# A change to a kernel

A Trainium2 kernel in raw Bass. Each change is traced through the code before it is run; then its result is given, and at the end why.

## The inputs

From the reference program:

~~~python
kernel_name = 'mk_hybrid_d1_jaxref_r8_7d6f32'
~~~

The reference program's inputs, by name, type and shape:

~~~text
L0_attn_a_x: float32 [8, 512, 128]
L0_attn_a_gamma: float32 [128]
L0_attn_a_beta: float32 [128]
L0_attn_a_W_in: float32 [128, 512]
L0_attn_a_W_conv: float32 [256, 4]
L0_attn_a_b_conv: float32 [256]
L0_attn_a_W_x: float32 [256, 40]
L0_attn_a_W_dt: float32 [8, 256]
L0_attn_a_b_dt: float32 [256]
L0_attn_a_A_log: float32 [256, 16]
L0_attn_a_Dskip: float32 [256]
L0_attn_a_W_out: float32 [256, 128]
L0_attn_b_W1: float32 [128, 512]
L0_attn_b_b1: float32 [512]
L0_attn_b_W2: float32 [128, 512]
L0_attn_b_b2: float32 [512]
L0_attn_b_Wz: float32 [512, 512]
L0_attn_b_bz: float32 [512]
L0_attn_b_Wh: float32 [512, 512]
L0_attn_b_bh: float32 [512]
L0_attn_b_Wo: float32 [512, 128]
L0_attn_b_bo: float32 [128]
L0_ffn_w_up: float32 [512, 128]
L0_ffn_w_down: float32 [128, 512]
~~~

## The kernel

This version passes the check below. Parts that the changes do not touch are left out, as marked.

~~~python
from contextlib import ExitStack
import concourse.bass as bass
from concourse import mybir
F32 = mybir.dt.float32
F32R = mybir.dt.float32r
ALU = mybir.AluOpType
ACT = mybir.ActivationFunctionType
AX_X = mybir.AxisListType.X
P = 128
ROWS, SEQ, D = 8, 512, 128
TILES = SEQ // P
INNER = 256
HALVES = INNER // P
STATE = 16
TAPS = 4
RANK = 8
FF = 512
FB = FF // P
LN_EPS = 1e-5
RMS_EPS = 1e-8
SCAN = 4
BACK = SCAN + STATE
SLOTS = BACK + 4
GATE_SLOTS, KEEP_SLOTS, NEW_SLOTS = (4, 6, 9, 14), (5, 7, 10, 15), (5, 7, 12, 16)
LAG = {"a": 1, "b": 2, "c": 3}
FIRST_FULL = 3
ROUNDS = ROWS + 3
BANKS = (["c.up1", "a.norm1", "c.up3", "a.up1", "a.up3", "b.h0", "b.h1", "a.sumsq", "a.down",
          "c.sumsq", "c.down", "a.norm2", "a.in0", "a.in2", "a.in4", "a.in6", "b.norm3"],
         ["c.up0", "c.up2", "a.up0", "a.up2", "b.z0", "b.z1", "b.z2", "b.h2", "b.z3", "b.h3",
          "b.out", "a.in1", "a.in3", "a.in5", "a.in7"])
WORK_BANK = {p: k for k in range(2) for p in BANKS[k]}
def mark(i, product):
    def there(r):
        return [p for p in BANKS[WORK_BANK[product]] if LAG[p[0]] <= r < LAG[p[0]] + ROWS]
    if isinstance(i, int):
        return sum(len(there(r)) for r in range(i)) + there(i).index(product) + 1
    every = there(FIRST_FULL)
    before = sum(len(there(r)) for r in range(FIRST_FULL))
    return (i - FIRST_FULL) * len(every) + before + every.index(product) + 1
def build(nc, x, gamma, beta, W_in, W_conv, b_conv, W_x, W_dt, b_dt, A_log, Dskip, W_out,
          W1, b1, W2, b2, Wz, bz, Wh, bh, Wo, bo, w_up, w_down, out):
    ctx = ExitStack()
    with ctx:
        def sb(name, shape, dt=F32):
            return ctx.enter_context(nc.sbuf_tensor(name, shape, dt))
        def sem(name):
            return ctx.enter_context(nc.semaphore(name))
        def flat(a):
            return a.rearrange("p a b -> p (a b)")
        ident = sb("ident", [P, P])
        ones = sb("ones", [P, P])
        minus_half = sb("minus_half", [P, 8])
        plus_half = sb("plus_half", [P, 8])
        pick = sb("pick", [P, 2 * STATE], F32R)
        gamma_c, beta_c = sb("gamma_c", [P, 1]), sb("beta_c", [P, 1])
        taps_c = sb("taps_c", [P, HALVES, TAPS])
        b_conv_c, b_dt_c = sb("b_conv_c", [P, HALVES]), sb("b_dt_c", [P, HALVES])
# ... lines 59 to 100 left out
        NORMS = (1, 2, 3)
# ... lines 102 to 107 left out
        n_tok = sb("n_tok", [P, TILES, D])
# ... lines 109 to 132 left out
        def pb(name, shape):
            return ctx.enter_context(nc.psum_tensor(name, shape, F32))
# ... lines 135 to 178 left out
        def wait(eng, s, value):
            if not (isinstance(value, int) and value == 0):
                eng.wait_ge(s, value)
        def full(eng, i, p):
            wait(eng, s_full[WORK_BANK[p]], mark(i, p))
        def evacuated(eng, i, p):
            wait(eng, s_evac[WORK_BANK[p]], mark(i, p))
        def bank_free(eng, i, p):
            wait(eng, s_evac[WORK_BANK[p]], mark(i, p) - 1)
        def work_of(p):
            return work[WORK_BANK[p]]
        def made(p):
            return s_full[WORK_BANK[p]], 1
        def emptied(p):
            return s_evac[WORK_BANK[p]], 1
        def cols(j):
            return slice(j * P, (j + 1) * P)
        def rounds(eng, pre, mix, a, b, c, extra, late=None):
            def one(i, parts):
                for s in range(SLOTS):
                    if "p" in parts:
                        pre(i + 1, s)
                    if "m" in parts:
                        mix(i, s)
                    if "a" in parts:
                        a(i, i - 1, s)
                    if "c" in parts:
                        c(i, i - 3, s)
                    if "b" in parts:
                        b(i, i - 2, s)
                    if late is not None and "m" in parts:
                        late(i, s)
                    if extra is not None and isinstance(i, int) and i >= 0:
                        extra(i, s)
            one(-1, "p")
            one(0, "pm")
            one(1, "pma")
            one(2, "pmab")
            with eng.Fori(FIRST_FULL, ROWS - 1) as i:
                one(i, "pmabc")
            one(ROWS - 1, "mabc")
            one(ROWS, "abc")
            one(ROWS + 1, "bc")
            one(ROWS + 2, "c")
        block = ctx.enter_context(nc.Block())
        W_MIX, W_TAIL = 16 * (9 + 2 + 4), 16 * (9 + TILES)
        @block.sync
        def _(sp):
            def load_x(b):
                wait(sp, s_htok, b)
                wait(sp, s_base, b)
                sp.dma_start(x_tok[:, :, :], x[bass.ds(b, 1), :, :].rearrange("a (j p) d -> (a p) j d", p=P)
                             ).then_inc(s_x_in, 16)
            def store(i, t):
                evacuated(sp, i, "c.down")
                sp.dma_start(out[bass.ds(t, 1), :, :].rearrange("a (j p) d -> (a p) j d", p=P), out_tok[:, :, :]
                             ).then_inc(s_out, 16)
# ... lines 236 to 276 left out
        def _(pool):
# ... lines 278 to 295 left out
                    pool.tensor_tensor(wzh_lo[:, k, :], wzh_f[:, k, :], wzh_hi[:, k, :].bitcast(F32), ALU.subtract
                                       ).then_inc(s_lozh, 1)
            def mix_root(b):
                pool.wait_ge(s_mvv, b + 1)
                pool.tensor_tensor(flat(m_root[:, :, :]), flat(m_vv[:, :, :]), minus_half[:, :], ALU.pow
                                   ).then_inc(s_mroot, 1)
            def mix_base(b):
                pool.wait_ge(s_mgs, 2 * b + 2)
                wait(pool, s_x1, b)
                pool.sem_inc(s_passed)
                for j in range(TILES):
                    last = pool.tensor_scalar(base_tok[:, j, :], x_tok[:, j, :], m_gain[:, j:j + 1],
                                              m_shift[:, j:j + 1], ALU.mult, ALU.add)
                last.then_inc(s_base, 1)
            def mix_h_lo(b):
                pool.wait_ge(s_hhi, b + 1)
                wait(pool, s_z, 2 * b)
                pool.tensor_tensor(h_lo[:, :], h_f, h_hi[:, :].bitcast(F32), ALU.subtract).then_inc(s_hlo, 1)
            def mix_inflow(b, n):
                pool.wait_ge(s_ball, STATE * b + n + 1)
                pool.wait_ge(s_scan, STATE * b + n - 1)
                pool.tensor_tensor(inflow[:, n % 2, :, :], dtu[:, :, :],
                                   b_all[:, n % 2, :].unsqueeze(1).broadcast_to([P, HALVES, SEQ]), ALU.mult
                                   ).then_inc(s_inflow, 1)
            def pre(b, s):
                if s == 16:
                    mix_root(b)
                if s == 20:
                    mix_h_lo(b)
            def mix(b, s):
                n = s - SCAN
                if s == 1:
                    mix_base(b)
                if 1 <= n < STATE - 1:
                    mix_inflow(b, n + 1)
            def norm_root(t, m):
                pool.wait_ge(s_vv[m], t + 1)
                pool.tensor_tensor(flat(root[m][:, :, :]), flat(vv[m][:, :, :]),
                                   (minus_half if m == 2 else plus_half)[:, :], ALU.pow).then_inc(s_root[m], 1)
            def ffn_sumsq(t, c):
                sq = square[c]
                pool.wait_ge(s_sq[c], FB * t + 4)
                pool.tensor_tensor(sq[:, 0:2, :], sq[:, 0:2, :], sq[:, 2:4, :], ALU.add).then_inc(s_sq2[c], 1)
                pool.wait_ge(s_sq2[c], t + 1)
                pool.tensor_tensor(sq_sum[c], sq[:, 0, :], sq[:, 1, :], ALU.add).then_inc(s_sqsum[c], 1)
            def ffn_rms(i, c):
                evacuated(pool, i, c + ".sumsq")
                pool.tensor_tensor(rms[c][:, :], ms[c][:, :], plus_half[:, 0:TILES], ALU.pow).then_inc(s_rms[c], 1)
            def gru_in_lo(i, j):
                pool.wait_ge(s_inhi, FB * (i - 1) + j + 1)
                pool.tensor_tensor(in_lo[:, j, :], in_f[:, j, :], in_hi[:, j, :].bitcast(F32), ALU.subtract
                                   ).then_inc(s_inlo, 1)
            def gru_keep(t, j):
                pool.wait_ge(s_gate1, FB * t + j + 1)
                if j >= 2:
                    pool.wait_ge(s_hid, FB * t + j - 1)
                pool.sem_inc(s_passed)
                pool.tensor_scalar(keep[:, j % 2, :], gate[:, j % 2, :], -0.5, 1.0, ALU.mult, ALU.add
                                   ).then_inc(s_keep, 1)
            def x2b(i, t):
                evacuated(pool, i, "a.down")
                if not isinstance(i, int) or i >= LAG["b"]:
                    evacuated(pool, i, "b.out")
                pool.tensor_tensor(x2b_tok[:, :, :], x2_tok[:, :, :], bo_tok[:, :, :], ALU.add).then_inc(s_x2b, 1)
            def a(i, t, s):
                if s == 0:
                    norm_root(t, 1)
                if s == 6:
                    ffn_sumsq(t, "a")
                if s == 9:
                    ffn_rms(i, "a")
                if s == 12:
                    norm_root(t, 2)
                if s == 20:
                    x2b(i, t)
                if s == 23:
                    for j in range(FB):
                        gru_in_lo(i, j)
            def b(i, t, s):
                if s in KEEP_SLOTS:
                    gru_keep(t, KEEP_SLOTS.index(s))
                if s == 19:
                    norm_root(t, 3)
            def c(i, t, s):
                if s == 8:
                    ffn_sumsq(t, "c")
                if s == 13:
                    ffn_rms(i, "c")
            pool.wait_ge(s_const, 3)
            pool.wait_ge(s_w_tail, W_TAIL)
            rounds(pool, pre, mix, a, b, c, prepare)
        @block.scalar
        def _(act):
            def prepare(i, s):
                if (i, s) == (0, SCAN + 1):
                    act.wait_ge(s_w_tail, W_TAIL)
                    act.activation(w12_hi[:, :], w12_f, ACT.Copy).then_inc(s_hi12, 1)
                    act.wait_ge(s_w_zh, 32)
                if i == 0 and s in (SCAN + 3, SCAN + 5, SCAN + 7, SCAN + 9):
                    k = (s - SCAN - 3) // 2
                    act.activation(wzh_hi[:, k, :], wzh_f[:, k, :], ACT.Copy).then_inc(s_hizh, 1)
                if (i, s) == (0, SCAN + 11):
                    act.wait_ge(s_tern_t, 1)
                    act.activation(up_t[:, :], work[0][:, :], ACT.Copy).then_inc(s_tern, 1)
                    act.wait_ge(s_tern_t, 2)
                    act.activation(flat(down_t[:, :, :]), work[1][:, :], ACT.Copy).then_inc(s_tern, 1)
            def mix_h(b):
                act.wait_ge(s_ht, b + 1)
                act.activation(h_f, b_ps[:, :], ACT.Identity, bias=beta_c[:, 0:1], scale=gamma_c[:, 0:1])
                act.activation(h_hi[:, :], b_ps[:, :], ACT.Identity, bias=beta_c[:, 0:1], scale=gamma_c[:, 0:1]
                               ).then_inc(s_hhi, 1)
            def mix_z(b, i):
                act.wait_ge(s_z, 2 * b + 2 - i)
                act.activation(flat(z_tok[:, 2 * i:2 * i + 2, :]), y_ps[i][:, :], ACT.Silu).then_inc(s_ztok, 1)
            def mix_u(b, h):
                act.wait_ge(s_conv, HALVES * TAPS * b + HALVES * (TAPS - 1) + h + 1)
                act.activation(u[:, h, :], conv[:, h, :], ACT.Silu).then_inc(s_u, 1)
            def mix_xd(b):
                act.wait_ge(s_xdbl, b + 1)
                act.activation(xd[:, :], b_ps[:, :], ACT.Copy).then_inc(s_xdhi, 1)
            def mix_softplus(b):
                for h in range(HALVES):
                    act.wait_ge(s_relu, HALVES * b + h + 1)
                    act.activation(sp_abs[:, h, :], dA[:, h, :], ACT.Abs, bias=b_dt_c[:, h:h + 1]
                                   ).then_inc(s_sparg, 1)
                act.wait_ge(s_sparg, HALVES * b + HALVES)
                act.activation(sp_abs, sp_abs, ACT.Exp, scale=-1.0).then_inc(s_spexp, 1)
                act.wait_ge(s_spexp, b + 1)
                act.activation(sp_abs, sp_abs, ACT.Ln, bias=1.0).then_inc(s_spln, 1)
            def mix_b(b, n):
                act.wait_ge(s_bps, STATE * b + n + 1)
                act.wait_ge(s_inflow, STATE * b + n - 1)
                act.activation(b_all[:, n % 2, :], b_ps[:, :], ACT.Copy).then_inc(s_ball, 1)
            def mix_decay(b, n):
                if n == 0:
                    act.wait_ge(s_dt, b + 1)
                    act.wait_ge(s_zero, b + 1)
                else:
                    act.wait_ge(s_scan, STATE * b + n)
                act.activation(dA[:, 0, :], dt[:, 0, :], ACT.Exp, scale=decay_c[:, 0, n:n + 1])
                act.activation(dA[:, 1, 1:SEQ], dt[:, 1, 1:SEQ], ACT.Exp, scale=decay_c[:, 1, n:n + 1]
                               ).then_inc(s_dA, 1)
            def mix_gated(b, h):
                act.wait_ge(s_gt, HALVES * b + h + 1)
                act.activation(gated[:, h, :], (b_ps, c_ps)[h][:, :], ACT.Copy).then_inc(s_gated, 1)
            def pre(b, s):
                if s == 19:
                    mix_h(b)
                if s == BACK + 3:
                    mix_u(b, 0)
                    mix_u(b, 1)
                    mix_z(b, 1)
            def mix(b, s):
                n = s - SCAN
                if s == 0:
                    mix_xd(b)
                    mix_z(b, 0)
                if s == 3:
                    mix_softplus(b)
                    mix_decay(b, 0)
                if 0 <= n < STATE - 1:
                    mix_decay(b, n + 1)
                if 0 <= n < STATE - 2:
                    mix_b(b, n + 2)
                if s == BACK + 1:
                    mix_gated(b, 0)
                    mix_gated(b, 1)
            def norm_hi(i, m):
                p = {1: "a.norm1", 2: "a.norm2", 3: "b.norm3"}[m]
                full(act, i, p)
                act.activation(n_hi[m][:, :], work_of(p)[:, :], ACT.Copy).then_inc(s_nhi[m], 1)
            def ffn_gelu(i, c, j):
                p = c + ".up%d" % j
                full(act, i, p)
                act.activation(gelu[c][:, j, :], work_of(p)[:, :], ACT.Gelu).then_inc(*emptied(p))
            def ffn_square(i, c, j):
                evacuated(act, i, c + ".up%d" % j)
                act.activation(square[c][:, j, :], gelu[c][:, j, :], ACT.Square).then_inc(s_sq[c], 1)
            def gru_in(i, j):
                p = "a.in%d" % j
                full(act, i, p)
                if j < FB:
                    act.activation(in_f[:, j, :], work_of(p)[:, :], ACT.Silu, bias=b1_c[:, j:j + 1]
                                   ).then_inc(*emptied(p))
                else:
                    act.activation(skip_f[:, j - FB, :], work_of(p)[:, :], ACT.Silu, bias=b2_c[:, j - FB:j - FB + 1]
                                   ).then_inc(*emptied(p))
            def gru_gate(i, t, j):
                p = "b.z%d" % j
                full(act, i, p)
                if j >= 2:
                    evacuated(act, i, "b.h%d" % (j - 2))
                    act.wait_ge(s_keep, FB * t + j - 1)
                act.activation(gate[:, j % 2, :], work_of(p)[:, :], ACT.Tanh, scale=0.5, bias=bzh_c[:, j:j + 1]
                               ).then_inc(*emptied(p))
                evacuated(act, i, p)
                act.activation(gate[:, j % 2, :], gate[:, j % 2, :], ACT.Copy, bias=1.0).then_inc(s_gate1, 1)
            IN_AT = {21: (0, 1), 22: (2, 3, 4, 5), 23: (6, 7)}
            def a(i, t, s):
                if s == 1:
                    norm_hi(i, 1)
                if s == 2:
                    for j in range(FB):
                        ffn_gelu(i, "a", j)
                if s in (4, 5):
                    ffn_square(i, "a", 2 * s - 8)
                    ffn_square(i, "a", 2 * s - 7)
                if s == 16:
                    norm_hi(i, 2)
                for j in IN_AT.get(s, ()):
                    gru_in(i, j)
            def b(i, t, s):
                if s in GATE_SLOTS:
                    gru_gate(i, t, GATE_SLOTS.index(s))
                if s == 23:
                    norm_hi(i, 3)
            def c(i, t, s):
                if s in (0, 1):
                    ffn_gelu(i, "c", 2 * s)
                    ffn_gelu(i, "c", 2 * s + 1)
                if s in (6, 7):
                    ffn_square(i, "c", 2 * s - 12)
                    ffn_square(i, "c", 2 * s - 11)
            act.wait_ge(s_w_mix, W_MIX)
            act.activation(decay_c[:, :, :], decay_c[:, :, :], ACT.Exp).then_inc(s_expA, 1)
            rounds(act, pre, mix, a, b, c, prepare)
        @block.vector
        def _(dve):
            def prepare_mix():
                dve.wait_ge(s_eye, 2)
                dve.tensor_tensor(pick[:, :], ident[:, 0:2 * STATE], ident[:, 2 * STATE:4 * STATE], ALU.add
                                  ).then_inc(s_pick, 1)
                dve.wait_ge(s_w_mix, W_MIX)
                dve.tensor_copy(win_hi[:, :], win_f).then_inc(s_win_hi, 1)
                dve.tensor_copy(wdt_hi[:, :], wdt_f[:, :]).then_inc(s_wdt_hi, 1)
                dve.wait_ge(s_win_hi, 1)
                dve.tensor_tensor(win_lo[:, :], win_f, win_hi[:, :].bitcast(F32), ALU.subtract).then_inc(s_win, 1)
                dve.wait_ge(s_wdt_hi, 1)
                dve.tensor_tensor(wdt_lo[:, :], wdt_f[:, :], wdt_hi[:, :].bitcast(F32), ALU.subtract
                                  ).then_inc(s_wdt, 1)
                dve.wait_ge(s_expA, 1)
                dve.tensor_scalar(decay_c[:, :, :], decay_c[:, :, :], -1.0, None, ALU.mult).then_inc(s_A, 1)
            def prepare(i, s):
                if (i, s) == (0, SCAN + 2):
                    dve.wait_ge(s_w_tail, W_TAIL)
                    dve.tensor_reduce(abs_sum[:, 0:1], flat(up_raw[:, :, :]), AX_X, ALU.add,
                                      apply_absolute_value=True).then_inc(s_abs, 1)
                    dve.tensor_reduce(abs_sum[:, 1:2], down_raw, AX_X, ALU.add, apply_absolute_value=True
                                      ).then_inc(s_abs, 1)
                if (i, s) == (0, SCAN + 4):
# ... lines 546 to 583 left out
            def mix_conv(b):
                if not (isinstance(b, int) and b == 0):
                    dve.wait_ge(s_acc, STATE * b - 1)
                for s in range(TAPS):
                    for h in range(HALVES):
                        w = taps_c[:, h, TAPS - 1 - s:TAPS - s]
                        if s == 0:
                            dve.wait_ge(s_xi, HALVES * b + h + 1)
                            dve.tensor_scalar(conv[:, h, :], dA[:, h, :], w, b_conv_c[:, h:h + 1], ALU.mult, ALU.add
                                              ).then_inc(s_conv, 1)
                        else:
                            dve.wait_ge(s_conv, HALVES * TAPS * b + HALVES * (s - 1) + h + 1)
                            dve.scalar_tensor_tensor(conv[:, h, s:SEQ], dA[:, h, 0:SEQ - s], w, conv[:, h, s:SEQ],
                                                     ALU.mult, ALU.add).then_inc(s_conv, 1)
            def mix_skip(b):
                dve.wait_ge(s_u, HALVES * b + HALVES)
                for h in range(HALVES):
                    last = dve.tensor_scalar(skip_u[:, h, :], u[:, h, :], skip_c[:, h:h + 1], None, ALU.mult)
                last.then_inc(s_skip, 1)
            def mix_xd_lo(b):
                dve.wait_ge(s_xdhi, b + 1)
                for q in (32, 96):
                    last = dve.tensor_tensor(xd[q:q + 32, :], b_ps[q:q + 32, :], xd[q:q + 32, :].bitcast(F32),
                                             ALU.subtract)
                last.then_inc(s_xdlo, 1)
            def mix_relu(b, h):
                dve.wait_ge(s_dtp, HALVES * b + h + 1)
                dve.tensor_scalar(sp_relu[:, h, :], dA[:, h, :], b_dt_c[:, h:h + 1], 0.0, ALU.add, ALU.max
                                  ).then_inc(s_relu, 1)
            def mix_b(b, n):
                dve.wait_ge(s_bps, STATE * b + n + 1)
                dve.tensor_copy(b_all[:, n, :], b_ps[:, :]).then_inc(s_ball, 1)
            def mix_zero(b):
                dve.wait_ge(s_sparg, HALVES * b + HALVES)
                dve.tensor_scalar(dA[:, 1, 0:1], ones[:, 0:1], 0.0, None, ALU.mult).then_inc(s_zero, 1)
            def mix_dt(b):
                dve.wait_ge(s_spln, b + 1)
                wait(dve, s_dA, STATE * b)
                dve.tensor_tensor(dt[:, :, :], sp_relu[:, :, :], sp_abs, ALU.add).then_inc(s_dt, 1)
                dve.wait_ge(s_dt, b + 1)
                dve.tensor_tensor(dtu[:, :, :], dt[:, :, :], u[:, :, :], ALU.mult).then_inc(s_dtu, 1)
            def mix_inflow(b, n):
                dve.wait_ge(s_dtu, b + 1)
                dve.wait_ge(s_ball, STATE * b + n + 1)
                if n == 0:
                    wait(dve, s_mix, b)
                else:
                    dve.wait_ge(s_y0, b + 1)
                dve.tensor_tensor(inflow[:, n, :, :], dtu[:, :, :],
# ... lines 633 to 647 left out
            def mix_gate(b):
                dve.wait_ge(s_acc, STATE * b + STATE)
                dve.wait_ge(s_ztok, 2 * b + 2)
                for i in range(2):
                    at = flat(z_tok[:, 2 * i:2 * i + 2, :])
                    dve.tensor_tensor(at, y_ps[i][:, :], at, ALU.mult).then_inc(s_gtok, 1)
            def mix_x1(b):
                dve.wait_ge(s_mix, b + 1)
                dve.wait_ge(s_base, b + 1)
                dve.tensor_tensor(flat(x1_tok[:, :, :]), y_ps[0][:, :], flat(base_tok[:, :, :]), ALU.add
                                  ).then_inc(s_x1, 1)
            def pre(b, s):
                if s == 16:
                    mix_norm(b)
                if s == 17:
                    mix_apply(b)
                if s == BACK + 1:
                    mix_conv(b)
            def mix(b, s):
                n = s - SCAN
                if s == 0:
                    mix_xd_lo(b)
                if s == 1:
                    mix_skip(b)
                if s == 2:
                    mix_relu(b, 0)
                    mix_relu(b, 1)
                    mix_b(b, 0)
                if s == 3:
                    mix_b(b, 1)
                    mix_zero(b)
                    mix_dt(b)
                    mix_inflow(b, 0)
                    mix_inflow(b, 1)
                if 0 <= n < STATE:
                    mix_scan(b, n)
                if 1 <= n <= STATE:
                    mix_read(b, n - 1)
                if s == BACK:
                    mix_gate(b)
                if s == BACK + 3:
                    mix_x1(b)
            def norm_stats(t, m, src):
                for j in range(TILES):
                    last = dve.bn_stats(stat[m][:, j, :], src[:, j, :])
                last.then_inc(s_stat[m], 1)
                dve.wait_ge(s_stat[m], t + 1)
                dve.sem_inc(s_passed)
                for j in range(TILES):
                    last = dve.bn_aggr(mv[m][:, j, :], stat[m][:, j, :])
                last.then_inc(s_mv[m], 1)
                dve.wait_ge(s_mv[m], t + 1)
                for k, eps in enumerate((LN_EPS, LN_EPS) if m == 2 else (0.0, LN_EPS)):
                    last = dve.tensor_scalar(vv[m][:, k, :], mv[m][:, :, 1], eps, None, ALU.add)
                last.then_inc(s_vv[m], 1)
            def norm_apply(t, m, src):
                dve.wait_ge(s_root[m], t + 1)
                by = root[m][:, 0, :]
                if m != 2:
                    dve.scalar_tensor_tensor(den[m][:, :], root[m][:, 1, :], RMS_EPS, root[m][:, 0, :],
                                             ALU.mult, ALU.add).then_inc(s_den[m], 1)
                    dve.wait_ge(s_den[m], t + 1)
                    dve.reciprocal(scale[m][:, :], den[m][:, :]).then_inc(s_scale[m], 1)
                    dve.wait_ge(s_scale[m], t + 1)
                    by = scale[m]
                for j in range(TILES):
                    last = dve.tensor_scalar(n_tok[:, j, :], src[:, j, :], mv[m][:, j, 0:1], by[:, j:j + 1],
                                             ALU.subtract, ALU.mult)
                last.then_inc(s_ntok[m], 1)
            def norm_lo(i, t, m):
                p = {1: "a.norm1", 2: "a.norm2", 3: "b.norm3"}[m]
                dve.wait_ge(s_nhi[m], t + 1)
                dve.tensor_tensor(n_lo[m][:, :], work_of(p)[:, :], n_hi[m][:, :].bitcast(F32), ALU.subtract
                                  ).then_inc(*emptied(p))
            def ffn_ms(i, c):
                p = c + ".sumsq"
                full(dve, i, p)
                dve.tensor_scalar(ms[c][:, :], work_of(p)[:, 0:TILES], 1.0 / FF, None, ALU.mult
                                  ).then_inc(*emptied(p))
            def ffn_out(i, t, c, src, dst):
                p = c + ".down"
                dve.wait_ge(s_rms[c], t + 1)
                dve.tensor_scalar(rden[c][:, :], rms[c][:, :], RMS_EPS, None, ALU.add).then_inc(s_rden[c], 1)
                dve.wait_ge(s_rden[c], t + 1)
                dve.reciprocal(rscale[c][:, :], rden[c][:, :]).then_inc(s_rscale[c], 1)
                dve.wait_ge(s_rscale[c], t + 1)
                full(dve, i, p)
                for j in range(TILES):
                    last = dve.scalar_tensor_tensor(dst[:, j, :], work_of(p)[:, cols(j)], rscale[c][:, j:j + 1],
                                                    src[:, j, :], ALU.mult, ALU.add)
                last.then_inc(*emptied(p))
            def gru_in_hi(i, t, j):
                evacuated(dve, i, "a.in%d" % j)
                dve.tensor_copy(in_hi[:, j, :], in_f[:, j, :]).then_inc(s_inhi, 1)
            def gru_new(i, t, j):
                p = "b.h%d" % j
                full(dve, i, p)
                dve.wait_ge(s_gate1, FB * t + j + 1)
                dve.scalar_tensor_tensor(mixed[:, j, :], work_of(p)[:, :], bh_c[:, j:j + 1], gate[:, j % 2, :],
                                         ALU.add, ALU.mult).then_inc(*emptied(p))
            def gru_scan(i, t, j):
                evacuated(dve, i, "b.h%d" % j)
                dve.wait_ge(s_keep, FB * t + j + 1)
                dve.tensor_tensor_scan(mixed[:, j, :], keep[:, j % 2, :], mixed[:, j, :], 0.0,
                                       ALU.mult, ALU.add).then_inc(s_hid, 1)
            def gru_mixed(t, j):
                dve.wait_ge(s_hid, FB * t + j + 1)
                dve.scalar_tensor_tensor(mixed[:, j, :], mixed[:, j, :], 0.5, skip_f[:, j, :], ALU.mult, ALU.add
                                         ).then_inc(s_mixed, 1)
            def gru_out(i, t):
                full(dve, i, "b.out")
                dve.wait_ge(s_x2b, t + 1)
                dve.wait_ge(s_out, 16 * t + 16)
                dve.tensor_tensor(flat(x3_tok[:, :, :]), work_of("b.out")[:, :], flat(x2b_tok[:, :, :]), ALU.add
                                  ).then_inc(*emptied("b.out"))
            def a(i, t, s):
                if s == 0:
                    dve.wait_ge(s_x1, t + 1)
                    norm_stats(t, 1, x1_tok)
                    norm_apply(t, 1, x1_tok)
                if s == 1:
                    norm_lo(i, t, 1)
                if s == 8:
                    ffn_ms(i, "a")
                if s == 11:
                    ffn_out(i, t, "a", x1_tok, x2_tok)
                    evacuated(dve, i, "a.down")
                    norm_stats(t, 2, x2_tok)
                if s == 13:
                    norm_apply(t, 2, x2_tok)
                if s == 17:
                    norm_lo(i, t, 2)
                if s == 23:
                    for j in range(FB):
                        gru_in_hi(i, t, j)
            def b(i, t, s):
                if s in NEW_SLOTS:
                    j = NEW_SLOTS.index(s)
                    gru_new(i, t, j)
                    gru_scan(i, t, j)
                    gru_mixed(t, j)
                if s == 19:
                    gru_out(i, t)
                    evacuated(dve, i, "b.out")
                    norm_stats(t, 3, x3_tok)
                if s == 22:
                    norm_apply(t, 3, x3_tok)
                if s == 23:
                    norm_lo(i, t, 3)
            def c(i, t, s):
                if s == 12:
                    ffn_ms(i, "c")
                if s == 15:
                    ffn_out(i, t, "c", x3_tok, out_tok)
            dve.wait_ge(s_const, 3)
            prepare_mix()
            rounds(dve, pre, mix, a, b, c, prepare)
        @block.tensor
        def _(pe):
            def three(dst, w_hi, w_lo, r_hi, r_lo, start=True, stop=True):
                pe.matmul(dst, w_hi, r_hi, start=start, stop=False)
                pe.matmul(dst, w_lo, r_hi, start=False, stop=False)
                return pe.matmul(dst, w_hi, r_lo, start=False, stop=stop)
            def prepare(i, s):
                if (i, s) == (0, SCAN + 3):
                    pe.wait_ge(s_abs, 2)
                    pe.matmul(work[0][:, 0:2], ones[:, :], abs_sum[:, :], start=True, stop=True
                              ).then_inc(s_abs_all, 1)
                if (i, s) == (0, SCAN + 10):
                    pe.wait_ge(s_sign, 1)
                    for k in range(FB):
                        last = pe.transpose(work[0][:, cols(k)], up_sign[:, k, :], ident[:, :])
                    last.then_inc(s_tern_t, 1)
                    pe.wait_ge(s_sign, 2)
                    for k in range(FB):
                        last = pe.transpose(work[1][:, cols(k)], down_sign[:, cols(k)], ident[:, :])
                    last.then_inc(s_tern_t, 1)
                if (i, s) == (0, SLOTS - 1):
                    pe.wait_ge(s_tern, 2)
                    pe.wait_ge(s_lo12, 1)
                    pe.wait_ge(s_lozh, FB)
            def mix_ht(b):
                pe.wait_ge(s_htok, b + 1)
                wait(pe, s_ball, STATE * b)
                for j in range(TILES):
                    last = pe.transpose(b_ps[:, cols(j)], h_tok[:, j, :], ident[:, :])
                last.then_inc(s_ht, 1)
            def mix_in(b):
                pe.wait_ge(s_hhi, b + 1)
                pe.wait_ge(s_hlo, b + 1)
                wait(pe, s_scan, STATE * b)
                for h in range(HALVES):
                    three(dA[:, h, :], win_hi[:, cols(h)], win_lo[:, cols(h)], h_hi[:, :], h_lo[:, :]
                          ).then_inc(s_xi, 1)
            def mix_zin(b, i):
                if i == 1:
                    wait(pe, s_gtok, 2 * b)
                else:
                    wait(pe, s_x1, b)
                for j in (2 * i, 2 * i + 1):
                    at = slice((j % 2) * INNER, (j % 2 + 1) * INNER)
                    last = three(y_ps[i][:, at], h_hi[:, cols(j)], h_lo[:, cols(j)],
                                 win_hi[:, INNER:2 * INNER], win_lo[:, INNER:2 * INNER])
                last.then_inc(s_z, 1)
            def mix_xdbl(b):
                pe.wait_ge(s_u, HALVES * b + HALVES)
                for h in range(HALVES):
                    last = pe.matmul(b_ps[:, :], wx_rep[:, h, :], u[:, h, :], start=(h == 0), stop=(h == HALVES - 1))
                last.then_inc(s_xdbl, 1)
            def mix_dtp(b):
                pe.wait_ge(s_xdlo, b + 1)
                for h in range(HALVES):
                    pe.matmul(dA[:, h, :], wdt_hi[:, cols(h)], xd[:, :], start=True, stop=False)
                    pe.matmul(dA[:, h, :], wdt_lo[:, cols(h)], xd[:, :], start=False, stop=True).then_inc(s_dtp, 1)
            def y_region(j, h):
                at = (j % 2) * INNER + h * P
                return y_ps[j // 2][:, at:at + P]
# ... lines 865 to 872 left out
            def mix_bn(b, n):
                if n:
                    pe.wait_ge(s_ball, STATE * b + n)
                pe.matmul(b_ps[:, :], pick[:, n:n + 1].broadcast_to([P, P]), xd[:, :], start=True, stop=True).then_inc(s_bps, 1)
            def mix_cn(b, n):
                if n:
                    pe.wait_ge(s_read, STATE * b + n)
                pe.matmul(c_ps[:, :], pick[:, STATE + n:STATE + n + 1].broadcast_to([P, P]), xd[:, :], start=True, stop=True).then_inc(s_cps, 1)
            def mix_acc(b, n):
                pe.wait_ge(s_read, STATE * b + n + 1)
                for h in range(HALVES):
                    for j in range(TILES):
                        last = pe.matmul(y_region(j, h), state[:, n % 3, h, cols(j)], ident[:, :], is_transpose=True,
                                         start=False, stop=(n == STATE - 1), skip_group_check=True)
                last.then_inc(s_acc, 1)
            def mix_gt(b):
                pe.wait_ge(s_gtok, 2 * b + 2)
                if isinstance(b, int) and b == ROWS - 1:
                    pe.wait_ge(s_ball, STATE * b + STATE)
                else:
                    pe.wait_ge(s_hhi, b + 2)
                for h in range(HALVES):
                    for j in range(TILES):
                        last = pe.transpose((b_ps, c_ps)[h][:, cols(j)], gated_tok[:, j, cols(h)], ident[:, :])
                    last.then_inc(s_gt, 1)
            def mix_out(b):
                pe.wait_ge(s_gated, HALVES * b + HALVES)
                for j in range(TILES):
                    for h in range(HALVES):
                        last = pe.matmul(y_ps[0][:, cols(j)], gated[:, h, cols(j)], wout_sb[:, h, :],
                                         start=(h == 0), stop=(h == HALVES - 1))
                last.then_inc(s_mix, 1)
            def pre(b, s):
                if s == 19:
                    mix_ht(b)
                if s == BACK:
                    mix_in(b)
                if s == BACK + 2:
                    mix_zin(b, 1)
                if s == BACK + 3:
                    mix_xdbl(b)
            def mix(b, s):
                n = s - SCAN
                if s == 0:
                    mix_zin(b, 0)
                if s == 1:
                    mix_dtp(b)
                if s == 2:
                    mix_bn(b, 0)
                    mix_skip(b)
                if s == 3:
                    mix_bn(b, 1)
                    mix_cn(b, 0)
                if 0 <= n < STATE - 2:
                    mix_bn(b, n + 2)
                if s == BACK + 1:
                    mix_gt(b)
                if s == BACK + 2:
                    mix_out(b)
            def late(b, s):
                n = s - SCAN
                if 1 <= n <= STATE:
                    if n < STATE:
                        mix_cn(b, n)
                    mix_acc(b, n - 1)
            def norm_t(i, t, m):
                p = {1: "a.norm1", 2: "a.norm2", 3: "b.norm3"}[m]
                pe.wait_ge(s_ntok[m], t + 1)
                bank_free(pe, i, p)
                for j in range(TILES):
                    last = pe.transpose(work_of(p)[:, cols(j)], n_tok[:, j, :], ident[:, :])
                last.then_inc(*made(p))
            def ffn_up(i, c, j):
                p = c + ".up%d" % j
                m = {"a": 1, "c": 3}[c]
                if j == 0:
                    if c == "a":
                        evacuated(pe, i, "a.norm1")
                    else:
                        evacuated(pe, i - 1, "b.norm3")
                bank_free(pe, i, p)
                pe.matmul(work_of(p)[:, :], up_t[:, cols(j)], n_hi[m][:, :], start=True, stop=False)
                pe.matmul(work_of(p)[:, :], up_t[:, cols(j)], n_lo[m][:, :], start=False, stop=True
                          ).then_inc(*made(p))
            def ffn_down(i, c, part):
                p = c + ".down"
                if part == 0:
                    evacuated(pe, i, c + ".up2")
                    evacuated(pe, i, c + ".up3")
                    bank_free(pe, i, p)
                for k in range(FB):
                    last = pe.matmul(work_of(p)[:, cols(part)], gelu[c][:, k, cols(part)], down_t[:, k, :],
                                     start=(k == 0), stop=(k == FB - 1))
                if part == TILES - 1:
                    last.then_inc(*made(p))
            def ffn_sumsq(i, t, c):
                p = c + ".sumsq"
                pe.wait_ge(s_sqsum[c], t + 1)
                bank_free(pe, i, p)
                for j in range(TILES):
                    last = pe.matmul(work_of(p)[:, j:j + 1], sq_sum[c][:, cols(j)], ones[:, 0:1],
                                     start=True, stop=True)
                last.then_inc(*made(p))
            def gru_in(i, j):
                p = "a.in%d" % j
                if j == 0:
                    evacuated(pe, i, "a.norm2")
                bank_free(pe, i, p)
                three(work_of(p)[:, :], w12_hi[:, cols(j)], w12_lo[:, cols(j)], n_hi[2][:, :], n_lo[2][:, :]
                      ).then_inc(*made(p))
            def gru_gate(i, t, which, j, k):
                p = "b.%s%d" % (which, j)
                if p == "b.z0":
                    pe.wait_ge(s_inlo, FB * t + k + 1)
                if k == 0:
                    bank_free(pe, i, p)
                at = (which == "h") * FF + j * P
                last = three(work_of(p)[:, :], wzh_hi[:, k, at:at + P], wzh_lo[:, k, at:at + P],
                             in_hi[:, k, :], in_lo[:, k, :], start=(k == 0), stop=(k == FB - 1))
                if k == FB - 1:
                    last.then_inc(*made(p))
            def gru_out(i, t, part):
                p = "b.out"
                if part == 0:
                    pe.wait_ge(s_mixed, FB * t + FB)
                    bank_free(pe, i, p)
                for k in range(FB):
                    last = pe.matmul(work_of(p)[:, cols(part)], mixed[:, k, cols(part)], wo_sb[:, k, :],
                                     start=(k == 0), stop=(k == FB - 1))
                if part == TILES - 1:
                    last.then_inc(*made(p))
            GATES_AT = {3: ("z", 0, (0, 1, 2, 3)), 4: ("h", 0, (0, 1, 2, 3)), 5: ("z", 1, (0, 1, 2, 3)),
                        6: ("h", 1, (0, 1, 2, 3)), 7: ("z", 2, (0, 1)), 8: ("z", 2, (2, 3)),
                        10: ("h", 2, (0, 1)), 11: ("h", 2, (2, 3)), 13: ("z", 3, (0, 1, 2, 3)),
                        15: ("h", 3, (0, 1, 2, 3))}
            IN_AT = {21: (0, 1), 22: (2, 3, 4, 5, 6, 7)}
            def a(i, t, s):
                if s == 1:
                    norm_t(i, t, 1)
                if s == 2:
                    for j in range(FB):
                        ffn_up(i, "a", j)
                if s == 8:
                    ffn_sumsq(i, t, "a")
                if s in (9, 10):
                    ffn_down(i, "a", 2 * (s - 9))
                    ffn_down(i, "a", 2 * (s - 9) + 1)
                if s == 16:
                    norm_t(i, t, 2)
                for j in IN_AT.get(s, ()):
                    gru_in(i, j)
            def b(i, t, s):
                if s in GATES_AT:
                    which, j, blocks = GATES_AT[s]
                    for k in blocks:
                        gru_gate(i, t, which, j, k)
                if s in (17, 18):
                    gru_out(i, t, 2 * (s - 17))
                    gru_out(i, t, 2 * (s - 17) + 1)
                if s == 23:
                    norm_t(i, t, 3)
            def c(i, t, s):
                if s in (0, 1):
                    ffn_up(i, "c", 2 * s)
                    ffn_up(i, "c", 2 * s + 1)
                if s == 11:
                    ffn_sumsq(i, t, "c")
                if s in (12, 14):
                    ffn_down(i, "c", s - 12)
                    ffn_down(i, "c", s - 11)
            pe.wait_ge(s_const, 3)
            pe.wait_ge(s_eye, 2)
            pe.wait_ge(s_win, 1)
            pe.wait_ge(s_wdt, 1)
            pe.wait_ge(s_pick, 1)
            pe.wait_ge(s_A, 1)
            rounds(pe, pre, mix, a, b, c, prepare, late)
_INS = ["x", "gamma", "beta", "W_in", "W_conv", "b_conv", "W_x", "W_dt", "b_dt", "A_log", "Dskip", "W_out",
        "W1", "b1", "W2", "b2", "Wz", "bz", "Wh", "bh", "Wo", "bo", "w_up", "w_down"]
def kernel(**inputs):
    import numpy as np
    import concourse.bacc as bacc
    from concourse import mybir
    from concourse.bass_utils import run_bass_kernel_spmd
    nc = bacc.Bacc("TRN2", target_bir_lowering=False, num_devices=1)
    short = {}
    for name, a in inputs.items():
        for prefix in ("L0_attn_a_", "L0_attn_b_", "L0_ffn_"):
            if name.startswith(prefix):
                short[name[len(prefix):]] = np.ascontiguousarray(a)
    arrays, args = {}, []
    for name in _INS:
        a = short[name]
        arrays[f"in_{name}"] = a
        args.append(nc.dram_tensor(f"in_{name}", a.shape, mybir.dt.from_np(a.dtype), kind="ExternalInput").ap())
    x = short["x"]
    args.append(nc.dram_tensor("out_x", x.shape, mybir.dt.from_np(x.dtype), kind="ExternalOutput").ap())
# ... lines 1070 to 1073 left out
~~~

## The check

Each version is built for the chip and then run in the instruction-level simulator with its race detector on. The run must end, and the outputs must be finite and agree with the reference within bounds. A version can fail by a data race, a semaphore race, a deadlock, NaN or inf, wrong values, a read of memory that it has not written, or a refusal by the build. The simulator fills memory that was never written with NaN and refuses most reads of bytes that still belong to an earlier tile.

## Change 1, to the kernel above

~~~diff
--- before.py
+++ after.py
@@ -21,14 +21,14 @@
 SCAN = 4
 BACK = SCAN + STATE
 SLOTS = BACK + 4
-GATE_SLOTS, KEEP_SLOTS, NEW_SLOTS = (4, 6, 9, 14), (5, 7, 10, 15), (5, 7, 12, 16)
+GATE_SLOTS, KEEP_SLOTS, NEW_SLOTS = (3, 5, 7, 9), (3, 5, 7, 9), (4, 6, 8, 11)
 LAG = {"a": 1, "b": 2, "c": 3}
 FIRST_FULL = 3
 ROUNDS = ROWS + 3
-BANKS = (["c.up1", "a.norm1", "c.up3", "a.up1", "a.up3", "b.h0", "b.h1", "a.sumsq", "a.down",
-          "c.sumsq", "c.down", "a.norm2", "a.in0", "a.in2", "a.in4", "a.in6", "b.norm3"],
-         ["c.up0", "c.up2", "a.up0", "a.up2", "b.z0", "b.z1", "b.z2", "b.h2", "b.z3", "b.h3",
-          "b.out", "a.in1", "a.in3", "a.in5", "a.in7"])
+BANKS = (["b.in6", "c.up1", "c.up3", "a.norm1", "a.up1", "a.up3", "b.h0", "b.h1", "b.h2", "c.sumsq",
+          "c.down", "a.sumsq", "a.down", "a.norm2", "a.in0", "a.in2", "a.in4"],
+         ["b.in7", "c.up0", "c.up2", "a.up0", "a.up2", "b.z0", "b.z1", "b.z2", "b.z3", "b.h3",
+          "b.out", "b.norm3", "a.in1", "a.in3", "a.in5"])
 WORK_BANK = {p: k for k in range(2) for p in BANKS[k]}
 def mark(i, product):
     def there(r):
@@ -320,7 +320,7 @@
             def pre(b, s):
                 if s == 16:
                     mix_root(b)
-                if s == 20:
+                if s == 19:
                     mix_h_lo(b)
             def mix(b, s):
                 n = s - SCAN
@@ -360,13 +360,13 @@
             def a(i, t, s):
                 if s == 0:
                     norm_root(t, 1)
-                if s == 6:
+                if s == 10:
                     ffn_sumsq(t, "a")
-                if s == 9:
+                if s == 15:
                     ffn_rms(i, "a")
-                if s == 12:
+                if s == 17:
                     norm_root(t, 2)
-                if s == 20:
+                if s == 19:
                     x2b(i, t)
                 if s == 23:
                     for j in range(FB):
@@ -374,12 +374,12 @@
             def b(i, t, s):
                 if s in KEEP_SLOTS:
                     gru_keep(t, KEEP_SLOTS.index(s))
-                if s == 19:
+                if s == 15:
                     norm_root(t, 3)
             def c(i, t, s):
-                if s == 8:
+                if s == 6:
                     ffn_sumsq(t, "c")
-                if s == 13:
+                if s == 10:
                     ffn_rms(i, "c")
             pool.wait_ge(s_const, 3)
             pool.wait_ge(s_w_tail, W_TAIL)
@@ -444,11 +444,11 @@
                 if s == BACK + 3:
                     mix_u(b, 0)
                     mix_u(b, 1)
-                    mix_z(b, 1)
             def mix(b, s):
                 n = s - SCAN
                 if s == 0:
                     mix_xd(b)
+                    mix_z(b, 1)
                     mix_z(b, 0)
                 if s == 3:
                     mix_softplus(b)
@@ -472,7 +472,7 @@
                 evacuated(act, i, c + ".up%d" % j)
                 act.activation(square[c][:, j, :], gelu[c][:, j, :], ACT.Square).then_inc(s_sq[c], 1)
             def gru_in(i, j):
-                p = "a.in%d" % j
+                p = ("a.in%d" if j < 6 else "b.in%d") % j
                 full(act, i, p)
                 if j < FB:
                     act.activation(in_f[:, j, :], work_of(p)[:, :], ACT.Silu, bias=b1_c[:, j:j + 1]
@@ -490,32 +490,34 @@
                                ).then_inc(*emptied(p))
                 evacuated(act, i, p)
                 act.activation(gate[:, j % 2, :], gate[:, j % 2, :], ACT.Copy, bias=1.0).then_inc(s_gate1, 1)
-            IN_AT = {21: (0, 1), 22: (2, 3, 4, 5), 23: (6, 7)}
+            IN_AT = {21: (0, 1), 22: (2, 3), 23: (4, 5)}
             def a(i, t, s):
-                if s == 1:
+                if s == 2:
                     norm_hi(i, 1)
-                if s == 2:
                     for j in range(FB):
                         ffn_gelu(i, "a", j)
-                if s in (4, 5):
-                    ffn_square(i, "a", 2 * s - 8)
-                    ffn_square(i, "a", 2 * s - 7)
-                if s == 16:
+                if s in (8, 9):
+                    ffn_square(i, "a", 2 * s - 16)
+                    ffn_square(i, "a", 2 * s - 15)
+                if s == 19:
                     norm_hi(i, 2)
                 for j in IN_AT.get(s, ()):
                     gru_in(i, j)
             def b(i, t, s):
+                if s == 0:
+                    gru_in(i, 6)
+                    gru_in(i, 7)
                 if s in GATE_SLOTS:
                     gru_gate(i, t, GATE_SLOTS.index(s))
-                if s == 23:
+                if s == 17:
                     norm_hi(i, 3)
             def c(i, t, s):
-                if s in (0, 1):
-                    ffn_gelu(i, "c", 2 * s)
-                    ffn_gelu(i, "c", 2 * s + 1)
-                if s in (6, 7):
-                    ffn_square(i, "c", 2 * s - 12)
-                    ffn_square(i, "c", 2 * s - 11)
+                if s == 1:
+                    for j in range(FB):
+                        ffn_gelu(i, "c", j)
+                if s in (4, 5):
+                    ffn_square(i, "c", 2 * s - 8)
+                    ffn_square(i, "c", 2 * s - 7)
             act.wait_ge(s_w_mix, W_MIX)
             act.activation(decay_c[:, :, :], decay_c[:, :, :], ACT.Exp).then_inc(s_expA, 1)
             rounds(act, pre, mix, a, b, c, prepare)
@@ -764,18 +766,19 @@
                 if s == 0:
                     dve.wait_ge(s_x1, t + 1)
                     norm_stats(t, 1, x1_tok)
+                if s == 1:
                     norm_apply(t, 1, x1_tok)
-                if s == 1:
+                if s == 2:
                     norm_lo(i, t, 1)
-                if s == 8:
+                if s == 14:
                     ffn_ms(i, "a")
-                if s == 11:
+                if s == 17:
                     ffn_out(i, t, "a", x1_tok, x2_tok)
                     evacuated(dve, i, "a.down")
                     norm_stats(t, 2, x2_tok)
-                if s == 13:
+                if s == 18:
                     norm_apply(t, 2, x2_tok)
-                if s == 17:
+                if s == 20:
                     norm_lo(i, t, 2)
                 if s == 23:
                     for j in range(FB):
@@ -786,18 +789,18 @@
                     gru_new(i, t, j)
                     gru_scan(i, t, j)
                     gru_mixed(t, j)
-                if s == 19:
+                if s == 15:
                     gru_out(i, t)
                     evacuated(dve, i, "b.out")
                     norm_stats(t, 3, x3_tok)
-                if s == 22:
+                if s == 16:
                     norm_apply(t, 3, x3_tok)
-                if s == 23:
+                if s == 18:
                     norm_lo(i, t, 3)
             def c(i, t, s):
-                if s == 12:
+                if s == 9:
                     ffn_ms(i, "c")
-                if s == 15:
+                if s == 13:
                     ffn_out(i, t, "c", x3_tok, out_tok)
             dve.wait_ge(s_const, 3)
             prepare_mix()
@@ -905,7 +908,7 @@
             def pre(b, s):
                 if s == 19:
                     mix_ht(b)
-                if s == BACK:
+                if s == BACK + 1:
                     mix_in(b)
                 if s == BACK + 2:
                     mix_zin(b, 1)
@@ -974,7 +977,7 @@
                                      start=True, stop=True)
                 last.then_inc(*made(p))
             def gru_in(i, j):
-                p = "a.in%d" % j
+                p = ("a.in%d" if j < 6 else "b.in%d") % j
                 if j == 0:
                     evacuated(pe, i, "a.norm2")
                 bank_free(pe, i, p)
@@ -1001,45 +1004,44 @@
                                      start=(k == 0), stop=(k == FB - 1))
                 if part == TILES - 1:
                     last.then_inc(*made(p))
-            GATES_AT = {3: ("z", 0, (0, 1, 2, 3)), 4: ("h", 0, (0, 1, 2, 3)), 5: ("z", 1, (0, 1, 2, 3)),
-                        6: ("h", 1, (0, 1, 2, 3)), 7: ("z", 2, (0, 1)), 8: ("z", 2, (2, 3)),
-                        10: ("h", 2, (0, 1)), 11: ("h", 2, (2, 3)), 13: ("z", 3, (0, 1, 2, 3)),
-                        15: ("h", 3, (0, 1, 2, 3))}
-            IN_AT = {21: (0, 1), 22: (2, 3, 4, 5, 6, 7)}
+            IN_AT = {21: (0, 1), 22: (2, 3, 4, 5)}
+            GATES_AT = {3: (("z", 0), ("h", 0)), 4: (("z", 1),), 5: (("h", 1),), 6: (("z", 2),), 7: (("h", 2),),
+                        8: (("z", 3),), 10: (("h", 3),)}
             def a(i, t, s):
-                if s == 1:
+                if s == 2:
                     norm_t(i, t, 1)
-                if s == 2:
                     for j in range(FB):
                         ffn_up(i, "a", j)
-                if s == 8:
+                if s == 14:
                     ffn_sumsq(i, t, "a")
-                if s in (9, 10):
-                    ffn_down(i, "a", 2 * (s - 9))
-                    ffn_down(i, "a", 2 * (s - 9) + 1)
-                if s == 16:
+                if s in (15, 16):
+                    ffn_down(i, "a", 2 * (s - 15))
+                    ffn_down(i, "a", 2 * (s - 15) + 1)
+                if s == 19:
                     norm_t(i, t, 2)
                 for j in IN_AT.get(s, ()):
                     gru_in(i, j)
             def b(i, t, s):
-                if s in GATES_AT:
-                    which, j, blocks = GATES_AT[s]
-                    for k in blocks:
+                if s == 0:
+                    gru_in(i, 6)
+                    gru_in(i, 7)
+                for which, j in GATES_AT.get(s, ()):
+                    for k in range(FB):
                         gru_gate(i, t, which, j, k)
-                if s in (17, 18):
-                    gru_out(i, t, 2 * (s - 17))
-                    gru_out(i, t, 2 * (s - 17) + 1)
-                if s == 23:
+                if s in (13, 14):
+                    gru_out(i, t, 2 * (s - 13))
+                    gru_out(i, t, 2 * (s - 13) + 1)
+                if s == 17:
                     norm_t(i, t, 3)
             def c(i, t, s):
-                if s in (0, 1):
-                    ffn_up(i, "c", 2 * s)
-                    ffn_up(i, "c", 2 * s + 1)
-                if s == 11:
+                if s == 1:
+                    for j in range(FB):
+                        ffn_up(i, "c", j)
+                if s == 9:
                     ffn_sumsq(i, t, "c")
-                if s in (12, 14):
-                    ffn_down(i, "c", s - 12)
-                    ffn_down(i, "c", s - 11)
+                if s in (11, 12):
+                    ffn_down(i, "c", 2 * (s - 11))
+                    ffn_down(i, "c", 2 * (s - 11) + 1)
             pe.wait_ge(s_const, 3)
             pe.wait_ge(s_eye, 2)
             pe.wait_ge(s_win, 1)
~~~

### Trace

**Step 1. The diff in order.**
- Constants: gate, keep and new slots become (3,5,7,9), (3,5,7,9), (4,6,8,11).
- `BANKS`: `a.in6`/`a.in7` become `b.in6`/`b.in7` (lag 2) at the head of each list; `b.h2` moves to bank 0, `b.norm3` to bank 1, and the rest is reordered.
- Pool: `mix_h_lo` 20→19; a: sumsq 10, rms 15, root 17, `x2b` 19; b: root 15; c: sumsq 6, rms 10.
- Scalar: `mix_z(b, 1)` goes to mix slot 0; norms, gelus and squares move; in6/in7 go to b at slot 0.
- Vector: `norm_apply` 1 at 1, `norm_lo` 1 at 2, ms 14, `ffn_out` and stats 2 at 17, apply 2 at 18, lo 2 at 20; b: out and stats 3 at 15, apply 3 at 16, lo 3 at 18; c: ms 9, out 13. Buffers: `n_tok`, `x2_tok`, `x3_tok`, the statistics.
- Tensor: `mix_in` 20→21; norm, up, sumsq, down, in, gate and out slots move accordingly.

**Step 2. Does PE issue in `BANKS` order?** Each slot runs pre, mix, a, c, b, late.
- Bank 0: in6 (0), c.up1, c.up3 (1), a.norm1, a.up1, a.up3 (2), h0 (3), h1 (5), h2 (7), c.sumsq (9), c.down (11–12), a.sumsq (14), a.down (15–16), a.norm2 (19), in0 (21), in2, in4 (22).
- Bank 1: in7, c.up0, c.up2, a.up0, a.up2, z0 (3), z1 (4), z2 (6), z3 (8), h3 (10), b.out (13–14), norm3 (17), in1, in3, in5.

Both agree with the lists. `bank_free` waits for `mark(i, p) - 1`, so each bank is handed over one product at a time and its two semaphores count in a fixed order.

**Step 3. Is `mark(i - 1, "b.norm3")` right at i = 3, where the linear formula is applied to round 2?** Round 2 holds no c products. The formula subtracts all c products of the bank and adds those ahead of norm3. Bank 1 has two, `c.up0` and `c.up2`, both ahead, so the two cancel and the mark is exact.

**Step 4. In6/in7 one round later.** They read `n_hi[2]`, `n_lo[2]` at slot 0 of the next round. The next writer of `n_hi[2]` waits for `full(act, i, p)` of a.norm2 at slot 19, produced by PE after those matmuls; the tensor-engine page of the Trainium skill states that matmuls complete in program order. `skip_f[:, 2]` is written when b.in6 is emptied, and its reader follows `full` of b.h2 in the same bank. `skip_f[:, 3]` goes through bank 1 to b.h3. `skip_f[:, 1]` (in5, bank 1) is covered because z0's `bank_free` precedes h1 on PE. The previous row's readers of `skip_f` are behind PE's `s_mixed` wait at slot 13.

**Step 5. Gate rotation and stalls.** Gate 2 (slot 7) waits for h0's evacuation (DVE slot 4) and `s_keep` (Pool slot 3). Gate 3 (slot 9) waits for h1 (slot 6). PE's h2 at 7 needs h1 emptied at 6; h3 at 10 needs z3 emptied at 9; c.sumsq at 9 needs h2 emptied at 8; b.out at 13 needs `s_mixed` from slot 11. Every producer has the earlier slot, so no cycle shows. `gru_out` at 15 waits for the store after `ffn_out` at 13; the sync loop is left out, so its own order cannot be checked.

**Step 6. `mix_in` and `mix_z`.** `mix_in` at 21 waits for `s_hlo`, made at Pool slot 19, and precedes DVE's `mix_conv` at 21, whose printed body waits for `s_xi`. The two `mix_z` calls keep order 1 then 0 and wait for 2b+1 and 2b+2. No fault appears here; `mix_skip` on PE is left out.

**Step 7. The single `n_tok`.** `n_tok = sb("n_tok", [P, TILES, D])` serves all three norms. DVE writes it in `norm_apply`, and PE reads it in `norm_t` through `pe.transpose(work_of(p)[:, cols(j)], n_tok[:, j, :], ident[:, :])`. A later write is protected when DVE has first run the preceding `norm_lo`, whose `s_nhi[m]` wait implies that the transposes ended.

In the passing version the DVE sequence is apply 1, lo 1, apply 2, lo 2, apply 3, lo 3. After the change it is apply 1 (1), lo 1 (2), apply 3 (16), then slot 18. There `one` calls a before b: `norm_apply(t, 2, x2_tok)` comes first and `norm_lo(i, t, 3)` second. The write for norm 2 therefore precedes the wait that covers PE's slot-17 transposes of norm 3. Does another wait order them?

**Step 8. Rounds with mix (2 to 7).** At DVE slot 18, mix runs before a and includes `mix_read(b, 13)`. PE's `late` at slot 17 issues `mix_cn(b, 13)` after `norm_t(i, t, 3)`. If the left-out `mix_read` waits for that `s_cps` increment, the transposes are done by then. Those rounds are plausibly covered, by accident.

**Step 9. Round 8, `one(ROWS, "abc")`.** There is no p and no m, so neither mix nor late runs; a has t = 7, b has t = 6.
- DVE 15: `gru_out`, stats 3. DVE 16: `norm_apply(6, 3)` writes `n_tok` and raises `s_ntok[3]` to 7.
- PE 17: waits for `s_ntok[3]` ≥ 7 and for b.out's evacuation, then reads `n_tok` into bank 1.
- DVE 17: `ffn_out` waits for `s_rms["a"]` and for `full` of a.down. PE issued a.down at 15–16, before norm 3's transposes, so that mark says nothing about them. Apart from a.down's evacuation, made by DVE, stats 2 then wait only for DVE's own semaphores.
- Pool 17: `norm_root(7, 2)` waits for `s_vv[2]` ≥ 8, a DVE semaphore.
- DVE 18: `dve.wait_ge(s_root[m], t + 1)` with 8; for m = 2 the den and reciprocal branch is skipped; four `tensor_scalar` instructions write `n_tok`.

Could the chain carry a PE completion indirectly? Pool's slot-15 wait concerns a.sumsq (PE 14), and its slot-17 wait concerns DVE. Neither follows PE's slot 17. The signals that do, `full` of b.norm3 through ACT to `s_nhi[3]`, reach DVE only in the following `norm_lo`. The overview page of the Trainium skill says that engines run in parallel and synchronize only by semaphores, so PE's read of row 6's `n_tok` and DVE's write of row 7's are unordered.

**Step 10. Remaining reuse, briefly.** Apply 3 at 16 follows lo 1 at 2, and the next round's apply 1 follows lo 2 at 20. `x2b` at 19 waits for `evacuated` of b.out before overwriting `x2b_tok`. `in_hi` at 23 is rewritten after DVE has seen full h3. These are ordered.

**Step 11. Weighing.** One fault stands: write-after-read on `n_tok` in round 8, slot 18 on DVE against slot 17 on PE, with no semaphore path under any schedule. No stall precedes it on the printed lines. Wrong values would need the write actually to land early; the detector should report the missing order first. The forecast is a data race.

Verdict before the run: it fails with a data race (chance of passing: 7 in 100).

### Result

The version failed with a data race.

~~~text
RaceCondition: Single-core race (core 0)
WRITE(n_tok) without proper synchronization with prior op READ(n_tok) which is PE instruction #3134, but this WRITE is only synchronized with PE instructions through #3133.
Prior Instruction I-6124 :  PE Matmult wait:S[work_evac1]>=104 out=[dt.float32@work1_set:[[512, 128], [1, 128]]] in=[dt.float32@ident_set:[[128, 128], [1, 128]], dt.float32@n_tok_set:[[512, 128], [1, 128]]] start_tensor_calc=True stop_tensor_calc=True is_transpose=True tile_size=(128, 128) tile_position=(0, 0) 
Current Instruction I-3487 : DVE TensorScalarPtr wait:S[root2_s]>=8 out=[dt.float32@n_tok_set:[[512, 128], [1, 128]]] in=[dt.float32@x2_tok_set:[[512, 128], [1, 128]], dt.float32@mv2_set:[[8, 128], [1, 1]], dt.float32@root2_set:[[8, 128], [1, 1]]] op0=AluOpType.subtract reverse0=False op1=AluOpType.mult reverse1=False apply_transpose=False is_tensor_scalar_addr=False is_scalar_tensor_tensor=False is_tensor_tensor_scan=False negate_second_output=False 
~~~

## Trying a fix

Steps 7 and 9 found this fault: PE #3134, a norm 3 transpose reading `n_tok`, against the DVE write that waits `root2_s` >= 8. Running `norm_apply(t, 2, x2_tok)` one slot later puts it behind `norm_lo(i, t, 3)`, whose `s_nhi[3]` wait supplies the order.

~~~diff
--- before.py
+++ after.py
@@ -777,5 +777,5 @@
                     evacuated(dve, i, "a.down")
                     norm_stats(t, 2, x2_tok)
-                if s == 18:
+                if s == 19:
                     norm_apply(t, 2, x2_tok)
                 if s == 20:
~~~

ACT raises `s_nhi[3]` only after `full` of b.norm3, so DVE at slot 19 has seen the transposes end. PE and ACT take norm 2 at 19 and DVE's `norm_lo` stays at 20. The write at 19 needs nothing printed from PE's norm 2 or later, so no cycle appears and no count changes. A second fault in the tail rounds, hidden by this one or resting on left-out lines, is the remaining risk; passing is likely. Chance of passing: 86 in 100.

The patched version passed the check.

The run confirms that the patched kernel passes; the patched version was not run on a chip. The patch cures the fault: the write now follows a wait that implies that the norm 3 transposes ended, by one slot number and no added wait. It gives up slot 18 for `norm_apply` 2, one line of the change. Moving `norm_lo(i, t, 3)` to slot 17 on DVE looks like another cure, untested.

## Why change 1 failed

The rule, which comes from the message, is that conflicting accesses on two engines need a semaphore path. In the passing kernel each `norm_lo` stood on DVE before the next write of `n_tok`, so its `s_nhi[m]` wait supplied that path. The overview page of the Trainium skill calls unsynchronized concurrent access a real hazard, so a chip could transpose row 7's data for row 6 (not run).

The trace in hindsight. The forecast was right. Steps 7 and 9 decided it and hold: the slot-18 order, then round 8, where no mix or `late` intervenes. Step 8's cover for rounds 2 to 7 rested on the left-out `mix_read` and was marked as such; the message names a round-8 pair, which fits that cover without showing the lines. Step 5's remark on the store rested on the left-out sync lines. The pass of the patched version settles, for the simulator, that the bank order, gate rotation and in6/in7 move hold.

To carry over. When slots are rescheduled around one shared buffer, list its writer, reader and releasing wait in each engine's issue order, including the order of calls inside one slot. Repeat this for the drain rounds, where stages whose waits may give accidental cover no longer run.
